# A change to a kernel

A Trainium2 kernel in Tile. Each change is traced through the code before it is run; then its result is given, and at the end why.

## The inputs

From the reference program:

~~~python
kernel_name = 'mk_prb_d1_jaxref_r8_d2275f'
_drawn_inputs = setup_inputs
def setup_inputs(seed: int=0):
    np.random.seed(seed)
    _w = jnp.asarray
    def _L0_attn_setup():
        import jax, jax.numpy as jnp
        import numpy as np
        B, S, E, H = (2, 256, 128, 8)
        DH = E // H
        F = DH // 2
        key = jax.random.key(seed)
        ks = jax.random.split(key, 7)
        sc = E ** (-0.5)
        return {'x': jax.random.normal(ks[0], (B, S, E), dtype=jnp.float32), 'Wq': jax.random.normal(ks[1], (E, E), dtype=jnp.float32) * sc, 'Wk': jax.random.normal(ks[2], (E, E), dtype=jnp.float32) * sc, 'Wv': jax.random.normal(ks[3], (E, E), dtype=jnp.float32) * sc, 'norm_w': jnp.ones((H, DH), dtype=jnp.float32), 'Wo': jax.random.normal(ks[4], (E, E), dtype=jnp.float32) * sc, 'bo': jnp.zeros((E,), dtype=jnp.float32), 'diff_weight': jnp.float32(0.2)}
    _L0_attn_in = _L0_attn_setup()
    def _L0_ffn_setup():
        import jax, jax.numpy as jnp
        import numpy as np
        D_MODEL, FF_DIM = (128, 256)
        N_SHARED, N_ROUTED, TOP_K = (1, 8, 2)
        BATCH, SEQ = (2, 256)
        key = jax.random.key(seed)
        ks = jax.random.split(key, 8)
        init = lambda k, shape: jax.random.normal(k, shape, jnp.float32) * 0.02
        x = jax.random.normal(ks[0], (BATCH, SEQ, D_MODEL), jnp.float32)
        Wg = init(ks[1], (D_MODEL, N_ROUTED))
        Ws1 = init(ks[2], (D_MODEL, FF_DIM))
        Ws3 = init(ks[3], (D_MODEL, FF_DIM))
        Ws2 = init(ks[4], (FF_DIM, D_MODEL))
        We1 = init(ks[5], (N_ROUTED, D_MODEL, FF_DIM))
        We3 = init(ks[6], (N_ROUTED, D_MODEL, FF_DIM))
        We2 = init(ks[7], (N_ROUTED, FF_DIM, D_MODEL))
        return {'x': x, 'Wg': Wg, 'Ws1': Ws1, 'Ws3': Ws3, 'Ws2': Ws2, 'We1': We1, 'We3': We3, 'We2': We2}
    _L0_ffn_in = _L0_ffn_setup()
    _d = {'L0_attn_x': _L0_attn_in['x'], 'L0_attn_Wq': _L0_attn_in['Wq'], 'L0_attn_Wk': _L0_attn_in['Wk'], 'L0_attn_Wv': _L0_attn_in['Wv'], 'L0_attn_norm_w': _L0_attn_in['norm_w'], 'L0_attn_Wo': _L0_attn_in['Wo'], 'L0_attn_bo': _L0_attn_in['bo'], 'L0_attn_diff_weight': _L0_attn_in['diff_weight'], 'L0_ffn_Wg': _L0_ffn_in['Wg'], 'L0_ffn_Ws1': _L0_ffn_in['Ws1'], 'L0_ffn_Ws3': _L0_ffn_in['Ws3'], 'L0_ffn_Ws2': _L0_ffn_in['Ws2'], 'L0_ffn_We1': _L0_ffn_in['We1'], 'L0_ffn_We3': _L0_ffn_in['We3'], 'L0_ffn_We2': _L0_ffn_in['We2']}
    _x0 = _d['L0_attn_x']
    _d['L0_attn_x'] = jax.random.normal(jax.random.fold_in(jax.random.key(seed), 1), (8, 512, 128), dtype=_x0.dtype)
    del _x0
    return _d
def setup_inputs(seed=0):
    import zlib
    import numpy as np
    out = dict(_drawn_inputs(seed))
    spreads = {'L0_attn_norm_w': (1.0, 0.2), 'L0_attn_bo': (0.0, 0.1)}
    factors = {'L0_ffn_Wg': 8.0,
     'L0_ffn_Ws1': 8.0,
     'L0_ffn_Ws3': 8.0,
     'L0_ffn_Ws2': 8.0,
     'L0_ffn_We1': 8.0,
     'L0_ffn_We3': 8.0,
     'L0_ffn_We2': 8.0}
    for name, (base, spread) in spreads.items():
        noise = np.random.default_rng([zlib.crc32(name.encode()), seed]).standard_normal(out[name].shape)
        drawn = base * np.exp(spread * noise) if base else spread * noise
        out[name] = jnp.asarray(drawn.astype(out[name].dtype))
    for name, factor in factors.items():
        out[name] = (out[name] * factor).astype(out[name].dtype)
    return out
~~~

## The kernel

This version passes the check below. Parts that the changes do not touch are left out, as marked.

~~~python
import math
from collections import deque
from contextlib import ExitStack
import concourse.bass as bass
import concourse.tile as tile
from concourse import mybir
from concourse.ap import dram_disjoint_views
from concourse.masks import make_identity, make_upper_triangular
from concourse._compat import with_exitstack
F32 = mybir.dt.float32
F32R = mybir.dt.float32r
I32 = mybir.dt.int32
AF = mybir.ActivationFunctionType
ALU = mybir.AluOpType
AX = mybir.AxisListType
PSUM = bass.MemoryType.PSUM
P = 128
H, DH, F = 8, 16, 8
LN_EPS = 1e-05
RMS_EPS = 1.1920928955078125e-07
TOP_K, N_SHARED = 2, 1
HH = 2 * H
STACK = 4 * F
SHIFT = STACK
WHOLE = 64
# ... lines 26 to 45 left out
):
    nc = tc.nc
    B, S, E = x.shape
    NT = S // P
    NE, _, FF = We1.shape
    NF = FF // P
    OUT_SCALE = 0.5 / (N_SHARED + TOP_K)
    TILES = B * NT
    BLOCKS = TOP_K * TILES + NE
    QUAD = 4
    QUADS = BLOCKS // QUAD
    assert BLOCKS % QUAD == 0
    const = ctx.enter_context(tc.tile_pool(name="const", bufs=1))
    p1 = ctx.enter_context(tc.tile_pool(name="p1", bufs=1))
    p2 = ctx.enter_context(tc.tile_pool(name="p2", bufs=2))
    p3 = ctx.enter_context(tc.tile_pool(name="p3", bufs=3))
    p4 = ctx.enter_context(tc.tile_pool(name="p4", bufs=4))
    p12 = ctx.enter_context(tc.tile_pool(name="p12", bufs=12))
    p9 = ctx.enter_context(tc.tile_pool(name="p9", bufs=9))
    ps_1 = ctx.enter_context(tc.tile_pool(name="ps_1", bufs=1, space=PSUM))
    ps_3 = ctx.enter_context(tc.tile_pool(name="ps_3", bufs=3, space=PSUM))
    dram = ctx.enter_context(tc.tile_pool(name="dram", bufs=1, space=bass.MemoryType.DRAM))
    def small_psum(name):
        return ps_3.tile([P, S], F32, tag="mm", name=name)
    SENT = E + 4
    def load_x(b, name, queue=nc.sync):
        xt = p9.tile([P, NT, SENT], F32, tag="x", name=f"{name}_{b}")
        queue.dma_start(out=xt[:, :, :E], in_=x[b].rearrange("(p t) e -> p t e", t=NT))
        return xt
    sent = {0: load_x(0, "xn")}
    WIDE = 2 * FF + NF * E
    def early(name, *widths):
        t = p12.tile([P, WIDE], F32, tag="w", name=name)
        begin = [sum(widths[:i]) for i in range(len(widths) + 1)]
        return [t[:, i:j] for i, j in zip(begin, begin[1:])]
# ... lines 81 to 84 left out
    for i, w in enumerate((Wq, Wk, Wv, Wo)):
        (nc.scalar if i < 2 else nc.sync).dma_start(out=w_raw[:, i, :], in_=w)
    for b in range(1, B):
        sent[b] = load_x(b, "xn", nc.scalar if b < 3 else nc.sync)
    xn = {b: t[:, :, :E] for b, t in sent.items()}
    minus_half = const.tile([P, NT], F32, name="minus_half")
    nc.gpsimd.memset(minus_half, -0.5)
    ident = const.tile([P, P], F32, name="ident")
# ... lines 93 to 97 left out
    wg = const.tile([P, NE], F32, name="wg")
    nc.sync.dma_start(out=wg, in_=Wg)
    LONG = H * S
    noughts = dram.tile([2, LONG], F32, name="noughts")
    dw = const.tile([P, 1], F32, name="dw")
    nw = const.tile([P, 1], F32, name="nw")
    bo_b = const.tile([P, E], F32, name="bo_b")
    s1 = const.tile([P, FF], F32, name="s1")
    s3 = const.tile([P, FF], F32, name="s3")
    s2 = const.tile([P, NF, E], F32, name="s2")
    def later_loads():
        nc.sync.dma_start(
            out=noughts.rearrange("a (p e) -> (a p) e", e=2 * LONG // P), in_=zeros[:, : 2 * LONG // P]
        )
        nc.sync.dma_start(out=dw, in_=diff_weight.partition_broadcast(P))
        nc.sync.dma_start(out=nw, in_=norm_w.rearrange("h (e o) -> (h e) o", o=1))
        nc.sync.dma_start(out=bo_b, in_=bo.partition_broadcast(P))
        nc.sync.dma_start(out=s1, in_=Ws1)
        nc.sync.dma_start(out=s3, in_=Ws3)
        nc.sync.dma_start(out=s2, in_=Ws2.rearrange("(c p) d -> p c d", p=P))
        nc.sync.dma_start(out=results[TOP_K * T + BLOCKS * P :, :], in_=zeros[0:1, :])
    experts = dram.tile([NE * P, WIDE], F32, name="experts")
    T = B * S
    slots = dram.tile([BLOCKS * P, SENT], F32, name="slots")
    results = dram.tile([TOP_K * T + BLOCKS * P + 1, E], F32, name="results")
    rev = const.tile([P, NE], F32, name="rev")
# ... lines 124 to 126 left out
    for i in range(2):
        vals.append(const.tile([P, NT, H, 32], F32, name=f"vals{i}"))
        qst.append(const.tile([P, H, S], F32R, name=f"qst{i}"))
        kst.append(const.tile([P, H, S], F32R, name=f"kst{i}"))
# ... lines 131 to 139 left out
    def later_constants():
        nc.gpsimd.memset(qst[1].bitcast(F32), 0.0)
        nc.gpsimd.memset(kst[1].bitcast(F32), 1.0)
        nc.gpsimd.memset(ones, 1.0)
        for e in range(NE):
            nc.gpsimd.memset(rev[:, e : e + 1], float(NE - e))
    state = {b: {} for b in range(B)}
    def norm(b):
        xt = xn[b]
        stats = p2.tile([P, NT, 6], F32, tag="stats", name=f"stats_{b}")
        both = p2.tile([P, NT, 2], F32, tag="both", name=f"both_{b}")
# ... lines 151 to 154 left out
        rstd = p2.tile([P, NT], F32, tag="rstd", name=f"rstd_{b}")
        nc.vector.tensor_scalar(rstd, both[:, :, 1], LN_EPS, None, ALU.add)
        nc.gpsimd.tensor_tensor(rstd, rstd, minus_half, ALU.pow)
        yield
        for t in range(NT):
            (nc.gpsimd if b else nc.vector).tensor_scalar(
                xt[:, t, :], xt[:, t, :], both[:, t, 0:1], rstd[:, t : t + 1], ALU.subtract, ALU.mult
            )
        yield
    def empty(q):
        fill = fills[q % 2]
        at = numbers_of["slot"][:, q * QUAD : (q + 1) * QUAD]
        nc.gpsimd.tensor_scalar(fill[:, :, E], at, float(TOP_K * T), None, ALU.add)
        nc.gpsimd.tensor_copy(fill[:, :, E + 1], at)
        nc.sync.dma_start(
            out=slots[q * QUAD * P : (q + 1) * QUAD * P, :].rearrange("(n p) e -> p n e", p=P), in_=fill
        )
        emptied.append(q)
    def turn(b):
        px = small_psum(f"px_{b}")
        for t in range(NT):
            nc.tensor.transpose(px[:, t * P : (t + 1) * P], xn[b][:, t, :], ident)
        xnT = p3.tile([P, S], F32, tag="xnT", name=f"xnT_{b}")
        return xnT, px
    gated = []
    pgs = []
    def gates(b, xnT):
        if not pgs:
            pgs.append(small_psum("pg"))
        for t in range(NT):
            i = b * NT + t
            nc.tensor.matmul(
                pgs[0][:, i * NE : (i + 1) * NE], xnT[:, t * P : (t + 1) * P], wg, start=True, stop=True
            )
    def norm_later(b):
        yield 0, 0
        yield "late"
        run(norm(b))
    def gates_later(rows):
        previous = None
        for b, ready_at in rows.items():
            while step < ready_at:
                yield 0, 0
            yield 1.35, 1
            if previous:
                gates(*previous)
            if b in state and "xnT" in state[b]:
                previous = b, state[b]["xnT"]
                continue
            xnT, px = turn(b)
            previous = b, xnT
            yield "late"
            nc.scalar.copy(xnT, px)
        yield 0.9, 0
        gates(*previous)
        yield "late"
        nc.scalar.activation(
            gate.rearrange("p t e -> p (t e)"), pgs[0][:, : TILES * NE], AF.Exp, scale=-1.0
        )
        held.pop()
        gated.append(True)
    share = const.tile([P, TOP_K, TILES], F32, name="share")
    expert_of = const.tile([P, BLOCKS], I32, name="expert_of")
    results_at = const.tile([P, BLOCKS], mybir.dt.uint32, name="results_at")
    def route():
        numbers = numbers_of["step"]
        wide = [P, TILES, NE]
        def temp(name, shape=wide):
            return const.tile(shape, F32, name=name)
        place = const.tile([P, TOP_K, TILES], mybir.dt.uint32, name="place")
        pauses = 0
        def pause():
            nonlocal pauses
            if pauses % 2 == 0:
                yield 0, 0
            yield ("soon", "late")[pauses % 2]
            pauses += 1
        yield from pause()
        nc.vector.tensor_scalar(gate, gate, 1.0, None, ALU.add)
        for half in range(2):
            yield from pause()
            some = gate[:, half * TILES // 2 : (half + 1) * TILES // 2, :]
            nc.vector.reciprocal(some, some)
        at, counts = early("at_counts", *[TILES * NE] * 2)
        at = at.rearrange("p (t e) -> p t e", e=NE)
        counts = counts.rearrange("p (e t) -> p e t", e=NE)
        (picked,) = early("picked", TOP_K * TILES * NE)
        picked = picked.rearrange("p (k t e) -> p k t e", k=TOP_K, e=NE)
        first = temp("first", [P, TILES])
        left = gate
        for k in range(TOP_K):
# ... lines 246 to 253 left out
            yield from pause()
            nc.vector.tensor_reduce(first, at, AX.X, ALU.max)
            nc.vector.tensor_tensor(
                picked[:, k], at, first.unsqueeze(2).to_broadcast(wide), ALU.is_equal
            )
        nc.gpsimd.tensor_tensor(at, picked[:, 0], picked[:, 1], ALU.add)
# ... lines 260 to 262 left out
        n = TILES * NE
        nc.tensor.matmul(pc[:, :n], before, flat, start=True, stop=True)
        nc.tensor.matmul(pc[:, n : 2 * n], ones[:, :P], flat, start=True, stop=True)
        yield "soon"
        total = temp("total", [P, TILES])
        nc.vector.tensor_tensor(total, share[:, 0, :], share[:, 1, :], ALU.add)
        nc.vector.reciprocal(total, total)
        for k in range(TOP_K):
            nc.vector.scalar_tensor_tensor(
                share[:, k, :], share[:, k, :], OUT_SCALE, total, ALU.mult, ALU.mult
            )
        yield "late"
        pauses = 0
        nc.vector.tensor_copy(
            counts, pc[:, n : 2 * n].rearrange("p (t e) -> p e t", e=NE)
        )
        ends = p2.tile([P, NE, TILES], F32, tag="h", name="ends")
# ... lines 280 to 294 left out
        steps = temp("steps", [P, TILES])
        nc.vector.tensor_scalar(steps, numbers[:, :TILES], float(P), None, ALU.mult)
        full = rest.rearrange("p t e -> p (t e)").rearrange("p (e t) -> p e t", e=NE)
        nc.vector.tensor_tensor(
# ... lines 299 to 309 left out
        past = p2.tile([P, BLOCKS, NE - 1], F32, tag="th", name="past")
# ... lines 311 to 318 left out
        nc.vector.tensor_copy(expert_of, owner)
        owned.append(True)
        yield "late"
        nc.vector.tensor_tensor(behind, behind, used, ALU.subtract)
        nc.vector.scalar_tensor_tensor(behind, behind, float(P), begin, ALU.mult, ALU.subtract)
# ... lines 324 to 333 left out
        slot = temp("slot_of", [P, TOP_K, TILES])
        for k in range(TOP_K):
            yield from pause()
            nc.vector.tensor_tensor(picked[:, k], picked[:, k], at, ALU.mult)
            nc.vector.tensor_reduce(slot[:, k, :], picked[:, k], AX.X, ALU.add)
            nc.vector.tensor_scalar(place[:, k, :], slot[:, k, :], 0.0, None, ALU.max)
        views = dram_disjoint_views(slots[:, :], TOP_K * TILES)
        def send(b, k, t):
            if k == t == 0:
                of_row = slice(b * NT, (b + 1) * NT)
                nc.gpsimd.tensor_scalar(sent[b][:, :, E], numbers_of["token"], float(b * S), None, ALU.add)
                nc.gpsimd.tensor_copy(sent[b][:, :, E + 1], slot[:, 0, of_row])
                nc.gpsimd.tensor_copy(sent[b][:, :, E + 2], share[:, 0, of_row])
# ... lines 347 to 350 left out
            nc.gpsimd.indirect_dma_start(
                out=views[TOP_K * i + k],
                out_offset=bass.IndirectOffsetOnAxis(ap=place[:, k, i : i + 1], axis=0),
                in_=sent[b][:, t, :],
                in_offset=None,
            )
            if (k, t) == (TOP_K - 1, NT - 1):
                rows_sent.append(b)
            if len(rows_sent) == B:
                routed.append(True)
                loads.extend(waiting)
        while len(emptied) < QUADS:
            yield 0, 0
        for b in range(B):
            for k in range(TOP_K):
                for t in range(NT):
                    errands.append(lambda b=b, k=k, t=t: send(b, k, t))
    blocks, done = {}, set()
    errands = deque()
# ... lines 370 to 373 left out
    mark = const.tile([1, 2], F32, name="mark")
    results_of = []
    owned, routed, fetched = [], [], []
    waiting = []
# ... lines 378 to 383 left out
    held = []
    combined = []
    def keep_expert(e):
        rows = slice(e * P, (e + 1) * P)
        nc.sync.dma_start(out=experts[rows, 0:FF], in_=We1[e])
        nc.sync.dma_start(out=experts[rows, FF : 2 * FF], in_=We3[e])
        nc.sync.dma_start(
            out=experts[rows, 2 * FF :].rearrange("p (c d) -> p c d", c=NF),
            in_=We2[e].rearrange("(c p) d -> p c d", p=P),
        )
    def in_blocks(out, rows, half):
        for i in range(2 * half, 2 * half + 2):
            some = slice(32 * i, 32 * i + 32)
            nc.sync.dma_start(
                out=out[some, :].rearrange("r (n e) -> r n e", e=32),
                in_=rows[:, some].rearrange("(n r) e -> r n e", r=32),
            )
    def fetch(q):
        xq = p3.tile([P, QUAD, SENT], F32, tag="xq", name=f"xq_{q}").rearrange("p n e -> p (n e)")
# ... lines 403 to 405 left out
        def take(half):
            in_blocks(xq[:, :S], these, half)
            if half:
                nc.sync.dma_start(
                    out=blocks[q][1], in_=these[:, E:].rearrange("(n p) e -> p n e", p=P)
                )
                landing.append(turns + 5)
        def load(n):
            w = p12.tile([P, WIDE], F32, tag="w", name=f"w_{q}_{n}")
# ... lines 415 to 424 left out
            if n == QUAD - 1:
                fetched.append(q)
                for half in range(2):
                    (loads if routed else waiting).append(lambda half=half: take(half))
        yield 0, 0
        yield "late"
        for n in range(0, QUAD, 2):
            loads.append(lambda n=n: (load(n), load(n + 1)))
    def swiglu(products, tag, name):
        yield 1.75, 2
        ph, pl = products()
        yield "soon"
        th = p2.tile([P, S], F32, tag="th", name=f"th_{name}")
        nc.scalar.activation(th, ph, AF.Tanh, scale=0.5)
        nc.vector.scalar_tensor_tensor(th, th, 1.0, ph, ALU.add, ALU.mult)
        yield "late"
        h = p2.tile([P, S], F32, tag=tag, name=f"h_{name}")
        nc.vector.tensor_tensor(h, th, pl, ALU.mult)
        return h
    def expert(q):
        yield 0, 0
        yield "late"
        tokens, sent_with, ws = blocks.pop(q)
        xT = p2.tile([P, S], F32, tag="xT", name=f"xT_{q}")
        nc.vector.transpose(xT, tokens)
        these = slice(q * QUAD, (q + 1) * QUAD)
        second = p2.tile([P, QUAD], F32, tag="rms", name=f"second_{q}")
        nc.vector.tensor_tensor(second, sent_with[:, :, 1], numbers_of["slot"][:, these], ALU.not_equal)
# ... lines 453 to 455 left out
        part = p4.tile([P, QUAD], F32, tag="part", name=f"part_{q}")
        nc.vector.tensor_tensor(part, second, sent_with[:, :, 3], ALU.mult)
        nc.vector.tensor_tensor(part, part, sent_with[:, :, 2], ALU.add)
        hs = []
        for c in range(NF):
            def products():
                pair = []
                for i in range(2):
                    ph = small_psum(f"ph_{q}_{c}_{i}")
                    for n in range(QUAD):
                        ns = slice(n * P, (n + 1) * P)
                        f = i * FF + c * P
                        nc.tensor.matmul(
                            ph[:, ns], ws[n][:, f : f + P], xT[:, ns], start=True, stop=True
                        )
                    pair.append(ph)
                return pair
            hs.append((yield from swiglu(products, "h", f"{q}_{c}")))
        yield 1.8, 1
        py = small_psum(f"py_{q}")
        for n in range(QUAD):
            ns = slice(n * P, (n + 1) * P)
            for c in range(NF):
# ... lines 479 to 481 left out
                )
        yield "late"
        y = p2.tile([P, QUAD, E], F32, tag="y", name=f"y_{q}")
        nc.scalar.copy(y.rearrange("p n e -> p (n e)"), py)
        if not results_of:
            results_of.extend(dram_disjoint_views(results[:, :], BLOCKS))
        def scatter(n):
            if n == 0:
                nc.gpsimd.tensor_tensor(
                    y, y, part.unsqueeze(2).to_broadcast([P, QUAD, E]), ALU.mult
                )
            j = q * QUAD + n
            nc.gpsimd.indirect_dma_start(
                out=results_of[j],
                out_offset=bass.IndirectOffsetOnAxis(ap=results_at[:, j : j + 1], axis=0),
                in_=y[:, n, :],
                in_offset=None,
            )
            if n == QUAD - 1:
                stored.add(q)
        for n in range(QUAD):
            errands.append(lambda n=n: scatter(n))
        done.add(q)
    def settle(b):
        st = state[b]
        st["sums"] = st.get("sums", 0) + 1
        if st["sums"] == 3:
            nc.sync.dma_start(out=out[b].rearrange("(p t) e -> p t e", t=NT), in_=st["r"])
            del state[b]
    def residual(b):
        st = state[b]
        yield 0, 0
        yield "late"
        def load():
            st["r"] = load_x(b, "r")[:, :, :E]
            if b >= AHEAD:
                st["s"] = p3.tile([P, QUAD, SENT], F32, tag="xq", name=f"s_{b}")[:, :, :E]
                nc.sync.dma_start(out=st["s"], in_=shared_sums[b].rearrange("(p t) e -> p t e", t=NT))
        loads.appendleft(load)
        while "r" not in st:
            yield 0, 0
        yield 0, 0
        yield "late"
        r = st["r"]
        nc.gpsimd.tensor_tensor(r, r, bo_b.unsqueeze(1).to_broadcast([P, NT, E]), ALU.add)
# ... lines 527 to 529 left out
    def combine(b):
# ... lines 531 to 534 left out
        for k in range(TOP_K):
            at = k * T + b * S
            pool, tag = ((p2, "y"), (p3, "xq"))[k]
            y = pool.tile([P, NT, (E, SENT)[k]], F32, tag=tag, name=f"ym_{b}_{k}")[:, :, :E]
# ... lines 539 to 544 left out
        for k, y in enumerate(ys):
            yield ("soon", "late")[k]
            (nc.vector, nc.gpsimd)[k].tensor_tensor(r, r, y, ALU.add)
        settle(b)
    def prepare(b):
        st = state[b]
        if "xnT" not in st:
            yield 0.45, 1
            st["xnT"], px = turn(b)
            yield "late"
            nc.scalar.copy(st["xnT"], px)
        xnT = st["xnT"]
        yield 1.75, 2
        pqs = [small_psum(f"pq_{b}_{i}") for i in range(2)]
        for i in range(2):
            nc.tensor.matmul(
                pqs[i],
                w_c[:, i].rearrange("p i f u -> p (i f u)") if b else w_rest[:, i],
                xnT,
                start=True,
                stop=True,
            )
        parts = []
        for i in range(2):
            yield ("soon", "late")[i]
            upper = p1.tile([P, S], F32R, tag=f"upper{i}", name=f"upper_{b}_{i}")
            nc.scalar.copy(upper, pqs[i])
            lower = p1.tile([P, S], F32R, tag=f"lower{i}", name=f"lower_{b}_{i}")
# ... lines 573 to 575 left out
        def no_shift():
            for half in range(2):
                nc.sync.dma_start(
                    out=q[64 * half + SHIFT : 64 * half + SHIFT + 2]
                    .bitcast(F32)
                    .rearrange("p u s -> p (u s)"),
                    in_=noughts,
                )
        def copy(part, i, s):
            row_of = (2 * part + s, part + 2 * s)[i]
            first = 0 if b else 2
            for half in range(2):
                (nc.scalar if b == 0 and i and part else nc.sync).dma_start(
                    out=(q, k)[i][64 * half + row_of : 64 * half + STACK : 4, first:, :].bitcast(F32),
                    in_=parts[i][part][64 * half : 64 * half + F * (H - first), :].bitcast(F32),
                )
        if b > 1:
            copies.append(no_shift)
        for part, i in ((0, 0), (0, 1), (1, 0), (1, 1)):
            for s in range(2):
                copies.append(lambda part=part, i=i, s=s: copy(part, i, s))
        yield 0.9, 1
        pv = small_psum(f"pv_{b}")
        for t in range(NT):
            nc.tensor.matmul(
                pv[:, t * P : (t + 1) * P],
                xnT[:, t * P : (t + 1) * P],
                w_t[:, 0, :],
                start=True,
                stop=True,
            )
        yield "late"
        nc.scalar.copy(
            vals[b % 2].rearrange("p t h e -> p (t h) e")[:, :, 0:DH],
            pv.rearrange("p (n e) -> p n e", e=DH),
        )
    ROWS = [slice(WHOLE * i, WHOLE * (i + 1)) for i in range(2)]
    apart = []
    def maxima(b, w):
        q, k = qst[b % 2], kst[b % 2]
        most = p2.tile([P, NT, 2, 2], F32, tag="most", name=f"most_{b}_{w}")
        for u in range(2):
            for t in range(NT):
                if apart:
                    for i in range(2):
                        sc = small_psum(f"mx_{b}_{w}_{u}_{t}_{i}")
                        nc.tensor.matmul(
                            sc,
                            q[ROWS[i], 2 * w + u, t * P : (t + 1) * P],
                            k[ROWS[i], 2 * w + u, :],
                            start=True,
                            stop=True,
                        )
                        nc.vector.tensor_reduce(
                            most[:, t, u, i : i + 1], sc, AX.X, ALU.max, negate=True
                        )
                    latest[:] = [most[0:1, t, u, :]]
                    yield
                    continue
                tag = "sc" if (b, w) == (0, 0) and t % 2 else "mx"
                sc = ps_1.tile([P, 2, S], F32, tag=tag, name=f"mx_{b}_{w}_{u}_{t}")
                for i in range(2):
                    nc.tensor.matmul(
                        sc[:, i, :],
                        q[ROWS[i], 2 * w + u, t * P : (t + 1) * P],
                        k[ROWS[i], 2 * w + u, :],
                        start=True,
                        stop=True,
                    )
                nc.vector.tensor_reduce(most[:, t, u, :], sc, AX.X, ALU.max, negate=True)
                latest[:] = [most[0:1, t, u, :]]
                yield
        parts = p2.tile([P, 2, 2, 2, NT], F32, tag="parts", name=f"parts_{b}_{w}")
# ... lines 649 to 654 left out
    turned = dram.tile([4 * B, 32, P], F32, name="turned")
    def into_queries(b, w, rows):
        n = rows.shape[0]
        for i in range(2):
            nc.sync.dma_start(
                out=qst[b % 2][64 * i + SHIFT : 64 * i + SHIFT + 2, 2 * w : 2 * w + 2, :].bitcast(F32),
                in_=rows[n // 2 * i : n // 2 * (i + 1), :],
            )
    def shift(b, w):
        if b == w == 0:
            parts = state[b].pop(("parts", w))
            pm = small_psum(f"pm_{b}_{w}")
            nc.tensor.transpose(pm[:32, :P], parts, ident)
            first = early("first_rows", P)[0][:32]
            nc.scalar.copy(first, pm[:32, :P])
            into_queries(b, w, first)
            return
        rows = p2.tile([P, 32], F32, tag="rows", name=f"rows_{b}_{w}")
        nc.vector.transpose(rows, state[b].pop(("parts", w)))
        all_rows = turned[4 * b + w]
        nc.sync.dma_start(out=all_rows.rearrange("c (k j) -> k c j", j=32), in_=rows)
        shifted.append(lambda: into_queries(b, w, all_rows))
    def scores(b, w, c, u):
        sc = ps_1.tile([P, 2, S], F32, tag="sc", name=f"sc_{b}_{w}_{c}_{u}")
        for i in range(2):
            nc.tensor.matmul(
                sc[:, i, :],
                kst[b % 2][ROWS[i], 2 * w + u, c * P : (c + 1) * P],
                qst[b % 2][ROWS[i], 2 * w + u, :],
                start=True,
                stop=True,
            )
        pe = p4.tile([P, 2, S], F32, tag="pe", name=f"pe_{b}_{w}_{c}_{u}")
        nc.scalar.activation(pe, sc, AF.Exp, scale=F**-0.5)
        return pe
    def weigh(b, w, c, pes):
        st = state[b]
        if c == 0:
            st["av"] = ps_1.tile([P, S], F32, tag="av", name=f"av_{b}_{w}")
# ... lines 694 to 703 left out
        if c == NT - 1:
            ov = st["ov", w] = p2.tile([P, S], F32, tag="ov", name=f"ov_{b}_{w}")
            nc.scalar.activation(ov, st["av"], AF.Identity, scale=sides)
    def shared_up(b, xnT):
        hs = []
        for c in range(NF):
            def products():
                pair = []
                for i, w in enumerate((s1, s3)):
                    ph = small_psum(f"ps_{b}_{c}_{i}")
                    nc.tensor.matmul(
                        ph, w[:, c * P : (c + 1) * P], xnT, start=True, stop=True
                    )
                    pair.append(ph)
                return pair
            hs.append((yield from swiglu(products, "hs", f"s_{b}_{c}")))
        return hs
    def shared(b):
        state[b]["h"] = yield from shared_up(b, state[b]["xnT"])
    def shared_down(b, hs):
        ph = small_psum(f"ph_{b}")
        for t in range(NT):
            ts = slice(t * P, (t + 1) * P)
            for i, left in enumerate(hs):
                nc.tensor.matmul(ph[:, ts], left[:, ts], s2[:, i, :], start=(i == 0), stop=(i == NF - 1))
        return ph
    def fold(b, w):
        st = state[b]
        yield 0.45, 1
        if w == 0:
            st["o"] = p2.tile([P, NT, H, DH], F32, tag="o", name=f"o_{b}")
        ov = st.pop(("ov", w))
        po = small_psum(f"po_{b}_{w}")
        for t in range(NT):
            nc.tensor.transpose(po[:, t * P : (t + 1) * P], ov[:, t * P : (t + 1) * P], ident)
        yield "late"
        pn = po.rearrange("p (n r) -> p n r", r=32)
        n = 4 * NT
        rec = p2.tile([P, n], F32, tag="rec", name=f"rec_{b}_{w}")
        nc.vector.reciprocal(rec, pn[:, :, DH])
        on = p2.tile([P, n, DH], F32, tag="on", name=f"on_{b}_{w}")
        nc.vector.tensor_tensor(
            on, pn[:, :, 0:DH], rec.unsqueeze(2).to_broadcast([P, n, DH]), ALU.mult
        )
        half = on.rearrange("p (t u i) e -> p t u i e", u=2, i=2)
        nc.gpsimd.tensor_tensor(
            st["o"][:, :, 2 * w : 2 * w + 2, :], half[:, :, :, 0], half[:, :, :, 1], ALU.add
        )
        st["folds"] = st.get("folds", 0) + 1
    heads = dram.tile([B, S, E], F32, name="heads")
    def conclude(b):
        st = state[b]
        o = st["o"].rearrange("p t h e -> p t (h e)")
        if b == B - 1:
            yield 0.45, 1
            pn = small_psum(f"pn_{b}")
            for t in range(NT):
                nc.tensor.transpose(pn[:, t * P : (t + 1) * P], o[:, t, :], ident)
            yield "soon"
            oT = p1.tile([P, S], F32, tag="oT", name=f"oT_{b}")
            nc.scalar.copy(oT, pn)
        else:
            yield 0, 0
            yield "soon"
            nc.sync.dma_start(out=heads[b].rearrange("(t p) e -> p t e", p=P), in_=o)
            yield 0, 0
            yield "soon"
            placed = p1.tile([P, S], F32, tag="placed", name=f"placed_{b}")
            for half in range(2):
                in_blocks(placed, heads[b], half)
            yield 0, 0
        yield "late"
        sq = p2.tile([P, 4 * NT, DH], F32, tag="on", name=f"sq_{b}").rearrange("p n e -> p (n e)")[:, :E]
        rms = p2.tile([P, NT], F32, tag="rms", name=f"rms_{b}")
        for t in range(NT):
            nc.vector.tensor_tensor_reduce(
                sq, o[:, t, :], o[:, t, :], 1.0 / E, RMS_EPS, ALU.mult, ALU.add, rms[:, t : t + 1]
            )
        nc.gpsimd.tensor_tensor(rms, rms, minus_half, ALU.pow)
        if b < B - 1:
            yield 0, 0
            yield "late"
            oT = p1.tile([P, S], F32, tag="oT", name=f"oT_{b}")
            nc.vector.transpose(oT, placed)
        yield 0.9, 1
        pz = small_psum(f"pz_{b}")
        for t in range(NT):
            ts = slice(t * P, (t + 1) * P)
            nc.tensor.matmul(pz[:, ts], oT[:, ts], w_t[:, 1, :], start=True, stop=True)
        yield "late"
        r = st["r"]
        for t in range(NT):
            nc.vector.scalar_tensor_tensor(
                r[:, t, :], pz[:, t * P : (t + 1) * P], rms[:, t : t + 1], r[:, t, :], ALU.mult, ALU.add
            )
        settle(b)
    shared_sums = dram.tile([B, S, E], F32, name="shared_sums")
    kept, done_ahead = [], []
    def shared_ahead(b):
        xnT = state[b].get("xnT")
        if xnT is None:
            yield 0.45, 1
            xnT, px = turn(b)
            yield "late"
            nc.scalar.copy(xnT, px)
        hs = yield from shared_up(b, xnT)
        yield 1.8, 1
        ph = shared_down(b, hs)
        yield "late"
        y = p2.tile([P, NT, E], F32, tag="y", name=f"ys_{b}")
        nc.scalar.copy(y.rearrange("p t e -> p (t e)"), ph)
        def keep():
            nc.sync.dma_start(out=shared_sums[b].rearrange("(p t) e -> p t e", t=NT), in_=y)
            kept.append(b)
        loads.appendleft(keep)
        done_ahead.append(b)
    def shared_out(b):
        st = state[b]
        yield 1.8, 1
        ph = shared_down(b, st["h"])
        yield "late"
        over.append(b)
        r = st["r"]
        nc.vector.tensor_tensor(r, ph.rearrange("p (t e) -> p t e", e=E), r, ALU.add)
        settle(b)
    STEPS = 4 * NT
    AHEAD = 1
    CATCH_UP = 2, 4, 6, 8
    MIX = 49
    EACH = 3.95
    LIGHT = 120
    ROOM = 3.6
    BANKS = 3
    jobs = []
    class Job:
        def __init__(self, first, last, pieces, part, ready, kept_off):
            self.first, self.last, self.left, self.part, self.ready = first, last, pieces, part, ready
            self.kept_off = kept_off
            self.next = None
        def go(self):
            self.next = next(self.part, None)
            if not isinstance(self.next, str):
                self.left -= 1
    def job(first, last, pieces, part, ready=None, kept_off=False):
        jobs.append(Job(first, last, pieces, part, ready or (lambda: True), kept_off))
    for b in range(3, B):
        job(b - 1, b - 1, 1, norm_later(b))
    job(2, 9, 8, gates_later({b: b + 1 for b in range(1, B)}))
    job(5, 18, 13, route(), lambda: gated)
    for b in range(B):
        at = STEPS * b
        st = state[b]
        if b == 1:
            job(1, 2, 2, prepare(b))
        elif b > 1:
            job(at - 16, at - 15, 3, prepare(b))
        if b < AHEAD:
            job(at + 5, at + 13, 2, shared(b), lambda b=b: len(over) == b)
            job(at + 12, at + 18, 1, shared_out(b), lambda st=st: "h" in st and "r" in st)
        else:
            n = int(13 + 5.3 * (b - AHEAD))
            job(n, n + 5, 4, shared_ahead(b), lambda b=b: len(done_ahead) == b - AHEAD)
        job(
            at + 3, at + 4, 1, residual(b), lambda b=b: len(rows_sent) >= b and (b < AHEAD or b in kept)
        )
        for w in range(4):
            n = at + 4 * w + (6 if (b, w) != (B - 1, 3) else 5)
            job(n, n + 1, 1, fold(b, w), lambda st=st, w=w: ("ov", w) in st)
        job(
            at + 17,
            at + 21,
            5 if b < B - 1 else 2,
            conclude(b),
            lambda st=st: st.get("folds") == 4 and "r" in st,
            kept_off=b < B - 1,
        )
    for q in range(QUADS):
        at = int(MIX + EACH * q)
        job(
            at - 5 if q > 1 else 0,
            at - 5,
            1,
            fetch(q),
            lambda q=q: (routed or (owned and q < 2)) and len(fetched) == q and (q < 3 or q - 3 in done),
        )
        job(at, at + 6, 4, expert(q), lambda q=q: len(landing) > q and turns >= landing[q])
    for b in range(B):
        at = int(MIX + EACH * QUADS + 3)
        job(
            at,
            at + b // 2,
            2,
            combine(b),
            lambda b=b: stored == set(range(QUADS)) and len(combined) >= b - 1,
        )
    def run(part):
        for _ in part:
            pass
    (before,) = early("before", P)
    numbers_of = {}
    fills = [
        early(f"fill{i}", QUAD * SENT)[0].rearrange("p (n e) -> p n e", e=SENT) for i in range(2)
    ]
    def count_up():
        make_upper_triangular(nc, before, diag=False)
        for name, shape, pattern, step in (
            ("step", [P, BLOCKS], [[1, BLOCKS]], 0),
            ("slot", [P, BLOCKS], [[P, BLOCKS]], 1),
            ("token", [P, NT], [[1, NT]], NT),
        ):
            (whole,) = early(f"{name}_i", shape[1])
            whole = whole.bitcast(I32)
            nc.gpsimd.iota(whole, pattern, base=0, channel_multiplier=step)
            t = numbers_of[name] = const.tile(shape, F32, name=name)
            nc.gpsimd.tensor_copy(t, whole)
        for f in fills:
            nc.gpsimd.memset(f, 0.0)
    tiles = iter([(b, w, n) for b in range(B) for w in range(4) for n in range(8)])
    streams = {}
    def next_maxima(n):
        for _ in range(n):
            found = next(tiles, None)
            if found is None:
                return
            b, w, k = found
            if k == 0:
                streams[b, w] = maxima(b, w)
            next(streams[b, w])
            if k == 7:
                run(streams.pop((b, w)))
                shift(b, w)
    with tc.manual_schedule():
        nc.scalar.activation(mark, minus_half[0:1, 0:2], AF.Exp)
        idle = small_psum("idle")
        some = kst[0][:, 2, :].bitcast(F32)
        def keep_clock():
            nc.tensor.matmul(idle, ident, some, start=True, stop=True)
        norms = {b: norm(b) for b in range(B)}
        next(norms[0])
        rows = const.tile([P, 5], F32, name="rows")
        rows_q, odd, rows_1, rows_k = (rows[:, i : i + 1] for i in range(4))
        signs = const.tile([P, 2], F32, name="signs")
        bits = partition.bitcast(I32)
        whole = early("bits", 3)[0].bitcast(I32)
        for i, n in enumerate((1, 0, 5)):
            nc.vector.tensor_scalar(
                whole[:, i : i + 1], bits, n, 1, ALU.logical_shift_right, ALU.bitwise_and
            )
        nc.vector.tensor_copy(rows[:, 0:3], whole)
        nc.vector.tensor_tensor(rows_k, odd, rows_1, ALU.mult)
        nc.vector.tensor_tensor(rows_k, odd, rows_k, ALU.subtract)
        for i, lower in enumerate((rows_q, rows_k)):
            nc.vector.tensor_scalar(signs[:, i : i + 1], lower, -2.0, 1.0, ALU.mult, ALU.add)
        run(norms[0])
        for _ in range(2):
            keep_clock()
        pw = ps_1.tile([P, S], F32, tag="av", name="pw")
        for i in range(4):
            nc.tensor.transpose(pw[:, i * P : (i + 1) * P], w_raw[:, i, :], ident)
        w_c = const.tile([P, 2, 2, F, H], F32, name="w_c")
        w_t = const.tile([P, 2, E], F32, name="w_t")
        for i in range(2):
            nc.vector.tensor_copy(
                four[:, i]
                .rearrange("p u (h c) -> p (u h) c", h=2)[:, :, :STACK]
                .rearrange("p n (f s) -> p n f s", s=4),
                pw[:, i * P : i * P + 4 * F]
                .rearrange("p (n f) -> p n f", f=F)
                .unsqueeze(3)
                .to_broadcast([P, 4, F, 4]),
            )
        xnT, px = turn(0)
        state[0]["xnT"] = xnT
        nc.scalar.copy(xnT, px)
        for i in range(2):
            w = pw[:, i * P : (i + 1) * P]
            nc.scalar.copy(
                w_rest[:, i]
                .rearrange("p (i c) -> p i c", i=2)[:, :, : F * (H - 2)]
                .rearrange("p i (f u) -> p i f u", f=F),
                w.rearrange("p (u i f) -> p i f u", i=2, f=F)[:, :, :, 2:],
            )
        def head(u, i):
            pd = small_psum(f"pd_{u}_{i}")
            nc.tensor.matmul(pd, four[:, i, u, :], xnT, start=True, stop=True)
            upper = p1.tile([P, S], F32R, tag=f"upper{i}", name=f"upper_{u}_{i}")
            nc.scalar.activation(
                upper, pd, AF.Identity, bias=rows_1 if i else 0.0, scale=signs[:, i : i + 1]
            )
            nc.vector.scalar_tensor_tensor(
                (qst, kst)[i][0][:, u, :], pd, (rows_q, rows_k)[i], upper.bitcast(F32), ALU.mult, ALU.add
            )
        for b in (1, 2):
            run(norms[b])
        later_loads()
        head(0, 0)
        head(0, 1)
        next_maxima(1)
        head(1, 0)
        next_maxima(1)
        head(1, 1)
        first = prepare(0)
        for _ in range(2):
            next(first)
        next(first)
        next(first)
        for i in range(2):
            w = pw[:, i * P : (i + 1) * P]
            nc.scalar.copy(w_c[:, i], w.rearrange("p (u i f) -> p i f u", i=2, f=F))
        nc.scalar.copy(w_t.rearrange("p i e -> p (i e)"), pw[:, 2 * P :])
        idle = ps_1.tile([P, S], F32, tag="av", name="idle")
        some = xnT
        next_maxima(1)
        state[1]["xnT"], px = turn(1)
        nc.scalar.copy(state[1]["xnT"], px)
        next_maxima(1)
        run(first)
        while copies:
            copies.popleft()()
        later_constants()
        next_maxima(1)
        keep_clock()
        next_maxima(1)
        gates(0, xnT)
        held.append(pgs[0])
        next_maxima(1)
        keep_clock()
        next_maxima(1)
        for _ in range(3):
            keep_clock()
        sides = const.tile([P, 1], F32, name="sides")
        nc.vector.memset(sides, 1.0)
        for i in (32, 96):
            nc.vector.tensor_scalar(sides[i : i + DH], dw[i : i + DH], -1.0, None, ALU.mult)
        keep = const.tile([P, 1], F32, name="keep")
        nc.vector.tensor_scalar(keep, dw, -1.0, 1.0, ALU.mult, ALU.add)
        nw_s = const.tile([P, 1], F32, name="nw_s")
        nc.vector.tensor_scalar(nw_s, nw, keep, None, ALU.mult)
        nc.vector.tensor_scalar(w_t[:, 1, :], w_t[:, 1, :], nw_s, None, ALU.mult)
        nc.gpsimd.tensor_scalar(bo_b, bo_b, keep, None, ALU.mult)
        nc.gpsimd.tensor_scalar(s2, s2, OUT_SCALE, None, ALU.mult)
        count_up()
        for q in range(0, QUADS, 2):
            loads.append(lambda q=q: (empty(q), empty(q + 1)))
        for e in range(NE):
            loads.append(lambda e=e: keep_expert(e))
        def keep_busy():
            nc.tensor.matmul(held[0][:, TILES * NE :], ident, s1[:, :], start=True, stop=True)
        def pieces(step):
            room, banks = ROOM if step < total else 99.0, BANKS - len(held)
            begun = []
            for j in sorted(jobs, key=lambda j: (j.last - j.left, j.first)):
                if step < j.first or (j.next is None and not j.ready()):
                    continue
                if j.kept_off and step % NT == 1:
                    continue
                j.next = j.next or next(j.part)
                cost, need = j.next
                late = step > j.last - j.left
                if need > banks or (cost > room + 0.5 * late and cost > 0 and not (late and begun == [])):
                    continue
                room -= cost
                banks -= need
                j.go()
                begun.append(j)
            return begun
        def follow(begun, when):
            for j in begun:
                if j.next == when:
                    j.go()
                    if j.next is None:
                        jobs.remove(j)
        total = STEPS * B
        pes = last = None
        step = 0
        while step < total + 1 or jobs or errands or loads:
            for second_half in range(2):
                if step < total:
                    b, r = divmod(step, STEPS)
                    w, c = divmod(r, NT)
                    pe = scores(b, w, c, second_half)
                    pes = [pe] if not second_half else pes + [pe]
                if shifted:
                    shifted.popleft()()
                if step >= LIGHT and not held:
                    held.append(small_psum("idle_late"))
                if turns < 9 or (turns < 17 and second_half) or LIGHT <= step < total:
                    keep_busy()
                next_maxima(1)
                turns += 1
                if errands:
                    if latest:
                        nc.gpsimd.tensor_copy(mark, latest.pop())
                    errands.popleft()()
                    if errands and not routed and not second_half and step % 3 == 0:
                        errands.popleft()()
                if copies and (turns % 3 or not loads):
                    copies.popleft()()
                elif loads:
                    loads.popleft()()
                if not second_half:
                    begun = pieces(step)
                    follow(begun, "soon")
                else:
                    follow(begun, "late")
                    if last is not None:
                        weigh(*last)
                    if turns in CATCH_UP:
                        keep_busy()
                        apart.append(True)
                        next_maxima(1)
                        apart.pop()
                    last = (b, w, c, pes) if step < total else None
            step += 1
_INS = [
    "L0_attn_x",
    "L0_attn_Wq",
    "L0_attn_Wk",
    "L0_attn_Wv",
    "L0_attn_norm_w",
    "L0_attn_Wo",
    "L0_attn_bo",
    "L0_attn_diff_weight",
    "L0_ffn_Wg",
    "L0_ffn_Ws1",
    "L0_ffn_Ws3",
    "L0_ffn_Ws2",
    "L0_ffn_We1",
    "L0_ffn_We3",
    "L0_ffn_We2",
]
_OUTS = [((8, 512, 128), "float32")]
def kernel(**inputs):
    import numpy as _np
    import concourse.bacc as _bacc
    import concourse.tile as _tile
    from concourse import mybir as _mybir
    from concourse.bass_utils import run_bass_kernel_spmd as _run
    nc = _bacc.Bacc("TRN2", target_bir_lowering=False, num_devices=1)
    arrays, args = {}, []
    for name in _INS:
        a = _np.ascontiguousarray(inputs[name])
        arrays[f"in_{name}_dram"] = a
        args.append(
            nc.dram_tensor(
                f"in_{name}_dram", a.shape, _mybir.dt.from_np(a.dtype), kind="ExternalInput"
            ).ap()
        )
    for i, (shape, dtype) in enumerate(_OUTS):
        dt = _mybir.dt.from_np(_np.dtype(dtype))
        args.append(nc.dram_tensor(f"out_{i}_dram", shape, dt, kind="ExternalOutput").ap())
    with _tile.TileContext(nc) as tc:
        kernel_body(tc, *args)
    r = _run(nc, [arrays], core_ids=[0])
    got = tuple(r.results[0][f"out_{i}_dram"] for i in range(len(_OUTS)))
    return got[0]
~~~

## The check

Each version is built for the chip and then run in the instruction-level simulator with its race detector on. The run must end, and the outputs must be finite and agree with the reference within bounds. A version can fail by a data race, a semaphore race, a deadlock, NaN or inf, wrong values, a read of memory that it has not written, or a refusal by the build. The simulator fills memory that was never written with NaN and refuses most reads of bytes that still belong to an earlier tile. Tile gives a tile its slot at its first write; tiles of one tag take their slots in the order in which the code first writes them, while other ready work may be reordered; a deadlock over slots is found when the kernel is built.

## Change 1, to the kernel above

~~~diff
--- before.py
+++ after.py
@@ -836,16 +836,16 @@
     BANKS = 3
     jobs = []
     class Job:
-        def __init__(self, first, last, pieces, part, ready, kept_off):
+        def __init__(self, first, last, pieces, part, ready, kept_off, lone):
             self.first, self.last, self.left, self.part, self.ready = first, last, pieces, part, ready
-            self.kept_off = kept_off
+            self.kept_off, self.lone = kept_off, lone
             self.next = None
         def go(self):
             self.next = next(self.part, None)
             if not isinstance(self.next, str):
                 self.left -= 1
-    def job(first, last, pieces, part, ready=None, kept_off=False):
-        jobs.append(Job(first, last, pieces, part, ready or (lambda: True), kept_off))
+    def job(first, last, pieces, part, ready=None, kept_off=False, lone=False):
+        jobs.append(Job(first, last, pieces, part, ready or (lambda: True), kept_off, lone))
     for b in range(3, B):
         job(b - 1, b - 1, 1, norm_later(b))
     job(2, 9, 8, gates_later({b: b + 1 for b in range(1, B)}))
@@ -868,7 +868,9 @@
         )
         for w in range(4):
             n = at + 4 * w + (6 if (b, w) != (B - 1, 3) else 5)
-            job(n, n + 1, 1, fold(b, w), lambda st=st, w=w: ("ov", w) in st)
+            easy = 3 <= b < B - 1
+            last = n + (3 if easy else 1)
+            job(n, last, 1, fold(b, w), lambda st=st, w=w: ("ov", w) in st, lone=easy)
         job(
             at + 17,
             at + 21,
@@ -1060,6 +1062,8 @@
                 j.next = j.next or next(j.part)
                 cost, need = j.next
                 late = step > j.last - j.left
+                if j.lone and room < ROOM and not late:
+                    continue
                 if need > banks or (cost > room + 0.5 * late and cost > 0 and not (late and begun == [])):
                     continue
                 room -= cost
~~~

### Trace

1. The hunks.
 - `Job.__init__` gains `lone` and stores it. `job` gains `lone=False` and passes it on. Only Python scheduling state is touched.
 - The fold jobs get `easy = 3 <= b < B - 1`, a deadline `last = n + (3 if easy else 1)`, and `lone=easy`. This moves the emission time of `fold`: tags `mm` (PSUM, 3), `ov`, `o`, `rec` and `on` (2 each), and through readiness `conclude` (`heads`, `placed`, `oT`, `rms`).
 - `pieces` skips a lone job that is not late once `room < ROOM`.
 - No instruction, operand, shape or semaphore call is added.

2. Names. `Job` is constructed only in `job`, which now passes seven values. Printed callers of `job` give `kept_off` by keyword or not at all, so nothing shifts position. `last` now exists in the kernel body during setup, and `pes = last = None` runs before the loop, so `if last is not None: weigh(*last)` still starts from None. Inside `Job.__init__`, `last` is a parameter. No stale integer reaches `weigh`.

3. Position of the new test. It follows `j.next = j.next or next(j.part)`. For a fold the first `next` runs `st = state[b]` and yields `0.45, 1`; no instruction is emitted. A skip leaves `j.next` as that tuple, and the next visit keeps it. `late = step > j.last - j.left` is computed before the test. Room starts as 3.6 and zero-cost pieces subtract exactly 0, so `room < ROOM` is false until a job with cost has begun. No job is lost by `continue`, since only `follow` removes jobs.

4. Fold times. Here B=8, NT=4, STEPS=16 and total=128.
 - The first changed fold is b=3, w=0: at=48, n=54, last=57, left=1. Its sort key is 56 and it is late at step 57.
 - The middle one, b=5, w=2, has n=94 and is late at 97.
 - The last, b=6, w=3, has n=114 and is late at 117.
 - All fall below LIGHT=120, so the late idle bank is not held.

5. Who takes room first? BLOCKS=2·32+8=72, so QUADS=18, and expert starts are `int(49+3.95q)`: 49, 52, 56, 60, ..., 116. An expert on time at its step has key at+2, and the key rises by one with each piece, so it equals step+2. At step n it ties with the fold's key n+2, and its smaller `first` puts it ahead. At n+1 the expert's key is n+3, so the fold sorts first and sees full room unless `prepare` or `conclude` took some. So n+1 is typical and n+3 is the usual limit. A lagging expert could push a fold to n+3, not stop it: late bypasses the new test.

6. Can a late fold still be refused? The older test remains: one bank of three, cost 0.45 against `room + 0.5`.
 - `prepare` (key step-2, two banks, 1.75) leaves one bank and 1.85 of room, so the fold fits.
 - `prepare` with two banks plus `conclude` with one would block for that step. But `prepare(b+1)` has three pieces from its first step at(b), while a w=0 fold of b is late only at at+9. A w=3 fold precedes its own `conclude`.
 - Two lagging experts could cost a step or so.

7. Does tag `ov` deadlock? Tile w is written in `weigh` at c=NT-1. `last` is delayed by one step, so the write falls in the second half of step at+4w+4; w+2's falls at at+4w+12. With two slots, w+2 needs w's reader emitted earlier. A late fold at n+3 = at+4w+9 emits its transposes in that step's first half, three steps ahead. Across a block boundary, w=3 of b is late at at+21, and `ov` of (b+1,1) is written at at+24. A further two-step refusal would still fit. The key `("ov", w)` differs by w and by `state[b]`, so nothing is overwritten in the dictionary.

8. PSUM of fold. `po` takes a `mm` slot and is consumed in the same step by `yield "late"` code: the reciprocal and the multiply on `nc.vector`. The budget `banks -= need` is unchanged, and the `apart` maxima run only at turns 2 to 8, far from step 54. VectorE takes one PSUM tensor input in each of these instructions; the second operand `rec` is in SBUF. The Trainium skill's PSUM page requires at most one such input, so the multiply is legal.

9. Readers of `o`. `conclude` needs `st.get("folds") == 4`, which is incremented at the end of fold's late part, after all writes to `st["o"]` are emitted. So it cannot read a missing quarter. `o_b` occupies a slot from about at+7; `o_{b+2}` is first written from about at+38, while `conclude(b)` ends near at+27. Two slots suffice.

10. Does a later `conclude` collide on tag `rms`? That tag has two slots and is shared with `second_q`. `rms_b` is written in piece 3 and read in piece 5. Two expert starts between them would make the second wait for a reader emitted later on the same VectorE queue: a deadlock.
 - `kept_off` skips step%4==1.
 - Fold at at+18: pieces at 19, 20, 22, 23, 24, gap 22→24.
 - Fold at at+19: pieces at 20, 22, 23, 24, 26, gap 23→26.
 - Fold at at+20 or at+21: pieces at 22, 23, 24, 26, 27, gap 24→27.

11. Real numbers for b=3 in the worst case. `rms_3` is written at 72 and read at 75. Scheduled expert starts are 72 and 76, and only the first can fall inside. At 72 `conclude`'s key is smaller, so `rms_3` precedes `second_6`. If pz slipped to 76, `conclude` would still sort before expert 7, so its late code would be emitted first. b=4, 5, 6 repeat this with at=64, 80, 96, since starts from 56 on are multiples of 4. Two experts begun in quick succession out of a backlog would be needed to break it; `fetch` and `load` are partly left out, so landing times cannot be fully computed. Typical fold time n+1 gives the gap 23→26 with one start.

12. Other tiles of `conclude`. `placed` and `oT` have one slot each and are used by consecutive concludes about 16 steps apart. `sq` in tag `on` is used inside one late part; `on` of a fold likewise. The `heads[b]` store and its reload are dependencies that Tile tracks. `settle` counts three sums in any order, and each addition to `r` is tracked, so a later `conclude(6)`, about step 123 at worst, may stand beside `combine(6)` without loss. `combine` is partly left out; its printed part adds to `r` and settles.

13. Weighing. The change moves existing instructions by a step, rarely three, with ordering still derived from tile accesses. The riskiest moved access is the fold's read of `ov` against the write two tiles on, closed by `late` at n+3 ahead of at+4w+12. Next is `rms` across `conclude`, closed by expert starts four steps apart. No fault is certain on the printed lines; the residual risk is a slot deadlock from an expert backlog. A pass is forecast.

Verdict before the run: it passes the check (chance of passing: 88 in 100).

### Result

The version passed the check.

## Why change 1 passed

A near version deadlocked:

~~~text
DeadlockException: Deadlock detected!
Tile h_s_1_0_1131 (needed by I-1132, InstTensorTensor from kernel.py::442) is waiting for a slot of tag 'hs' of pool 'p2' (bufs=2); all of that tag's slots are held by h_s_0_0_1030, h_s_0_1_1074.
Tile ph_0_1154 (needed by I-1155, InstMatmult from kernel.py::728) is waiting for a slot of tag 'mm' of pool 'ps_3' (bufs=3); all of that tag's slots are held by ps_1_0_1_1098, ps_1_1_0_1150, ps_1_1_1_1152.
If the tiles on a line above must be live at the same time, raise bufs= for their tag or give some of them another tag.
  line 1158, in kernel: with _tile.TileContext(nc) as tc:
~~~

From that version to this one:

~~~diff
--- before.py
+++ after.py
@@ -869,6 +869,7 @@
         for w in range(4):
             n = at + 4 * w + (6 if (b, w) != (B - 1, 3) else 5)
-            last = n + (4 if b < B - 1 else 1)
-            job(n, last, 1, fold(b, w), lambda st=st, w=w: ("ov", w) in st, lone=b < B - 1)
+            easy = 3 <= b < B - 1
+            last = n + (3 if easy else 1)
+            job(n, last, 1, fold(b, w), lambda st=st, w=w: ("ov", w) in st, lone=easy)
         job(
             at + 17,
~~~

The place most easily broken is tag `hs` of pool `p2` (two slots) at the start. `h_s_0_0` and `h_s_0_1` stay live until `shared_down(0)` in `shared_out(0)` reads them. `shared_ahead(1)` writes `h_s_1_0`, yet its readiness is only `len(done_ahead) == b - AHEAD`, already 0 == 0. No guard puts `shared_out(0)` first; the timetable alone does.

The message shows that order reversed in the near version: `h_s_1_0` waits for an `hs` slot, while `ph_0`, the output of `shared_down(0)`, waits for an `mm` slot behind `ps_1_0_1`, `ps_1_1_0` and `ps_1_1_1`. That version set `lone=b < B - 1` and `last = n + (4 if b < B - 1 else 1)`, so the folds of `b = 0`, due from steps 6, 10, 14 and 18, could move. They likely displaced `shared_out(0)`; the exact trips cannot be counted, since `route` is partly left out.

`easy = 3 <= b < B - 1` leaves those folds at `n + 1` and not lone. The first changed fold is due at step 54, so every choice through step 53 is the passing kernel's. Later `shared_ahead` jobs wait for the previous one to append to `done_ahead`, after its `shared_down`. The rule, that writes of one tag take slots in code order, comes from the stated check.

On a chip. No chip run of this version is shown, and a pass in the simulator leaves that open.

The trace in hindsight. The forecast was right, but the trace never examined tag `hs`, where the near version broke. Its nearest support is step 4: "The first changed fold is b=3, w=0: at=48, n=54"; it did not conclude that the emission before step 54 is unchanged. Step 7 closes `ov` correctly: read by at+4w+9, next write to that slot at at+4w+12.

Step 11 has one false claim: "b=4, 5, 6 repeat this". For b=6, at+24 is 120, and the last scheduled expert start is 116, so no scheduled start falls there. Step 10 is too strong in calling two expert starts inside the gap a deadlock: as the message above shows, a tile waits only when all slots of its tag are held, and the printed reader of `second_q` follows it closely on VectorE, so its slot can be free again for the next expert while `rms_b` still holds the other.

Step 13's "by a step, rarely three" is an estimate, and step 11's backlog doubt rested on the partly omitted `fetch` and `load`. The pass settles that no slot deadlock arises in this schedule.

To carry over. When a change postpones jobs in a hand-made timetable, check each tag shared by two jobs whose order rests on dates alone, here `hs` between `shared_out(0)` and `shared_ahead(1)`, and find the first step at which the schedule can differ.
